# A change to a kernel

A Trainium2 kernel in raw Bass. Each change is traced through the code before it is run; then its result is given, and at the end why.

## The inputs

From the reference program:

~~~python
kernel_name = 'mk_conv_seq_d2_conv_nchw256_8379a1'
_drawn_inputs = setup_inputs
def setup_inputs(seed: int = 0):
    np.random.seed(seed)
    _w = jnp.asarray
    def _rec_inputs():
        import jax
        import jax.numpy as jnp
        _gk = jax.random.key(seed)
        x = -0.0002928 + 1 * jax.random.normal(jax.random.fold_in(_gk, 1), (4, 256, 64, 64), jnp.float32)
        return x
    x = _rec_inputs()
    def _L0_conv_setup():
        import jax, jax.numpy as jnp
        import numpy as np
        from jax import lax
        B, C, H, W = (4, 256, 64, 64)
        DN = ('NCHW', 'OIHW', 'NCHW')
        key = jax.random.key(seed)
        k1, k2, k3, k4, k5 = jax.random.split(key, 5)
        x = jax.random.normal(k1, (B, C, H, W), dtype=jnp.float32)
        w1 = jax.random.normal(k2, (128, C, 7, 7), dtype=jnp.float32) * 0.02
        b1 = jax.random.normal(k3, (128,), dtype=jnp.float32) * 0.02
        w2 = jax.random.normal(k4, (49, 128, 1, 1), dtype=jnp.float32) * 0.02
        b2 = jax.random.normal(k5, (49,), dtype=jnp.float32) * 0.02
        return {'x': x, 'w1': w1, 'b1': b1, 'w2': w2, 'b2': b2}
    _L0_conv_all = _L0_conv_setup()
    _L0_conv_in = {k: v for k, v in _L0_conv_all.items() if k in ('w1', 'b1', 'w2', 'b2', )}
    del _L0_conv_all
    def _L1_conv_setup():
        import jax, jax.numpy as jnp
        import numpy as np
        LN_EPS = 1e-05
        key = jax.random.key(seed)
        k0, k1, k2, k3, k4 = jax.random.split(key, 5)
        B_, F_, H_, T_ = (8, 256, 64, 512)
        S = 32
        x = jax.random.normal(k0, (B_, F_, H_, T_), dtype=jnp.float32)
        A = 0.1 * jax.random.normal(k1, (S, S), dtype=jnp.float32)
        Bvec = 0.1 * jax.random.normal(k2, (S,), dtype=jnp.float32)
        Cmat = 0.1 * jax.random.normal(k3, (S, F_), dtype=jnp.float32)
        D = 0.1 * jax.random.normal(k4, (F_,), dtype=jnp.float32)
        ln_w = jnp.ones((F_,), dtype=jnp.float32)
        ln_b = jnp.zeros((F_,), dtype=jnp.float32)
        return {'x': x, 'A': A, 'Bvec': Bvec, 'Cmat': Cmat, 'D': D, 'ln_w': ln_w, 'ln_b': ln_b}
    _L1_conv_all = _L1_conv_setup()
    _L1_conv_in = {k: v for k, v in _L1_conv_all.items() if k in ('A', 'Bvec', 'Cmat', 'D', 'ln_w', 'ln_b', )}
    del _L1_conv_all
    return {
        "x": x,
        "L0_conv_w1": _L0_conv_in["w1"],
        "L0_conv_b1": _L0_conv_in["b1"],
        "L0_conv_w2": _L0_conv_in["w2"],
        "L0_conv_b2": _L0_conv_in["b2"],
        "L1_conv_A": _L1_conv_in["A"],
        "L1_conv_Bvec": _L1_conv_in["Bvec"],
        "L1_conv_Cmat": _L1_conv_in["Cmat"],
        "L1_conv_D": _L1_conv_in["D"],
        "L1_conv_ln_w": _L1_conv_in["ln_w"],
        "L1_conv_ln_b": _L1_conv_in["ln_b"],
    }
def setup_inputs(seed=0):
    import zlib
    import numpy as np
    out = dict(_drawn_inputs(seed))
    spreads = {'L1_conv_ln_w': (1.0, 0.2), 'L1_conv_ln_b': (0.0, 0.1)}
    factors = {'L0_conv_b1': 8.0, 'L0_conv_b2': 3.067}
    for name, (base, spread) in spreads.items():
        noise = np.random.default_rng([zlib.crc32(name.encode()), seed]).standard_normal(out[name].shape)
        drawn = base * np.exp(spread * noise) if base else spread * noise
        out[name] = jnp.asarray(drawn.astype(out[name].dtype))
    for name, factor in factors.items():
        out[name] = (out[name] * factor).astype(out[name].dtype)
    return out
~~~

## The kernel

This version passes the check below. Parts that the changes do not touch are left out, as marked.

~~~python
from contextlib import ExitStack
import concourse.bass as bass
from concourse import mybir
F32 = mybir.dt.float32
F16 = mybir.dt.float16
U32 = mybir.dt.uint32
ALU = mybir.AluOpType
ACT = mybir.ActivationFunctionType
AX = mybir.AxisListType.X
ABSMAX = bass.bass_isa.ReduceOp.absmax
P = 128
BATCH, CH, HEIGHT, WIDTH = 4, 256, 64, 64
HALVES = CH // P
MID = 128
K7 = 7
TAPS = K7 * K7
REL = TAPS - 1
TA, TB = 32, 16
ROWS, COLS = HEIGHT // 2, WIDTH // 2
# ... lines 20 to 25 left out
BANK = 512
LO = 64
STATE = 32
# ... lines 29 to 47 left out
COMP_GROUPS = ((4, 6), (0, 2), (5, 3), (1,))
GROUPS = len(COMP_GROUPS)
# ... lines 50 to 52 left out
ROW_COPIES, ROW_SUMS = 5, 16
# ... lines 54 to 74 left out
SCAN_STEPS = 6
XM, XALL, B48 = 128, 256, 390
# ... lines 77 to 81 left out
def conv_seq_kernel(nc, x, w1, b1, w2, b2, A, Bvec, Cmat, D, ln_w, ln_b, out):
    with ExitStack() as ctx:
# ... lines 84 to 89 left out
        id32 = sb("id32", [P, P])
        id16 = sb("id16", [P, P], F16)
        sel = sb("sel", [P, len(SEL_TAPS), (BROWS + 4) * COLS], F16)
        ones = sb("ones", [P, P])
        eps = sb("eps", [P, 1])
        mask = sb("mask", [P, 1])
        W = sb("W", [P, SETS, BLOCK_STEPS, 2 * REL], F16)
        bias = sb("bias", [P, 1])
        winv = sb("winv", [P, 1])
        yc = sb("yc", [P, HALVES, WIDTH])
# ... lines 100 to 102 left out
        raw0 = sb("raw0", [P, HALVES, PROWS, WIDTH])
        R = [sb(f"R{i}", [P, BUFFER_WINS[i], HALVES, WIDTH]) for i in range(6)]
# ... lines 105 to 110 left out
        with ExitStack() as early:
# ... lines 112 to 115 left out
            w1raw = tmp("w1raw", [P, HALVES, P * TAPS])
            wc = tmp("wc", [P, K7, HALVES, K7 * REL])
            ut = tmp("ut", [P, 8, HALVES, K7 * REL])
            w2raw = tmp("w2raw", [TAPS, MID])
            w2t = tmp("w2t", [MID, LO])
            w2last = tmp("w2last", [MID, 1])
            b1col = tmp("b1col", [MID, 1])
            b2col = tmp("b2col", [P, 1])
            b2row = tmp("b2row", [1, TAPS])
            gmax = tmp("gmax", [P, HALVES * GROUPS])
            tops = tmp("tops", [P, HALVES + 1])
            mrow = tmp("mrow", [HALVES + 1, 1])
            mdiag = tmp("mdiag", [HALVES + 1, HALVES + 1])
            wsc = tmp("wsc", [P, 10])
            powA = tmp("powA", [STATE, 2, 2, STATE])
            states = tmp("states", [STATE, WIDTH])
            cm = tmp("cm", [STATE, CH])
            pst = ptmp("pst", [P, 2, BANK])
            pcomp = ptmp("pcomp", [P, 2, 2 * BANK])
            pprod = ptmp("pprod", [P, CHUNKS, BANK])
        raw1 = sb("raw1", [P, HALVES, PROWS, WIDTH])
# ... lines 137 to 141 left out
        tg = sb("tg", [P, HALVES, 16, WIDTH])
        o = sb("o", [P, 2, HALVES, 16, WIDTH])
        chs = sb("chs", [P, 2 * BANK])
        E = chs[:, 0:16 * TAPS].rearrange("p (i k) -> p i k", k=TAPS)
# ... lines 146 to 151 left out
        s_w2, s_scan_in, s_d_in = sem("w2_in"), sem("scan_in"), sem("d_in")
        s_bias_in = sem("biases_in")
        s_ident, s_sel, s_const, s_border = sem("ident_set"), sem("select_set"), sem("constants_set"), sem("borders_set")
        s_mask = sem("mask_set")
        s_b2z, s_w2t, s_w2s = sem("b2_cleared"), sem("w2_turned"), sem("w2t_copied")
        s_prod, s_pcopy = sem("products_ready"), sem("products_copied")
        s_comp, s_wcp, s_gmax = sem("composite_ready"), sem("composite_copied"), sem("product_maxima")
        s_xturn, s_xrow, s_xall = sem("maxima_turned"), sem("maxima_steps"), sem("maxima_all")
        s_wscale, s_u = sem("wscale_steps"), sem("row_sum_steps")
        w_high, w_low = sem("w_high"), sem("w_low")
        s_bsum, s_bias = sem("bias_summed"), sem("bias_steps")
        s_at, s_pow, s_powc = sem("a_turned"), sem("powers_ready"), sem("powers_copied")
        s_yc = sem("yc_ready")
# ... lines 165 to 167 left out
        amax_part, amax_all, scale_steps = sem("amax_part"), sem("amax_all"), sem("scale_steps")
# ... lines 169 to 186 left out
        def weight_source(s):
            which, i, scale, step = WEIGHT_SOURCE[s]
            src = (wc if which == "wc" else ut)[:, i].rearrange("p h (v k) -> p (h v) k", k=REL)
            return src, wsc[:, scale:scale + 1], step and ROW_SUMS + step
# ... lines 191 to 205 left out
        def comp_row(h, row):
            i = next(i for i, rows in enumerate(COMP_GROUPS) if row in rows)
            k0 = LO * COMP_GROUPS[i].index(row)
            return GROUPS * h + i, slot_rows(GROUPS * h + i)[:, :, k0:k0 + REL]
        unused = W[:].rearrange("p s b k -> p (s b k)").bitcast(F32)
        GN = P * K7
        products = lambda h, i: (unused[:, 4096:4096 + GROUPS * GN], w1raw[:, 0, 0:GROUPS * GN])[h][:, i * GN:i * GN + GN]
# ... lines 213 to 218 left out
        def _(sp):
# ... lines 220 to 230 left out
            sp.dma_start(w2raw[:, :], w2.rearrange("k m a b -> k (m a b)")).then_inc(s_w2, 16)
# ... lines 232 to 235 left out
            sp.wait_ge(s_comp, HALVES * GROUPS)
# ... lines 237 to 250 left out
        def _(pool):
            def amax(n, par):
                pool.wait_ge(amax_part, 2 * n + 2)
                nc.gpsimd.partition_all_reduce(aall[:, par, :], amx[:, par, :], P, ABSMAX).then_inc(amax_all, 1)
# ... lines 255 to 287 left out
                    amax(n + 1, 1 - par)
                    make_c1(n + 1, 1 - par)
                sum_rows(m, 0)
                sum_squares(m, 0)
                sum_rows(m, 1)
                if nxt:
                    make_c0(n + 1, 1 - par)
                sum_squares(m, 1)
            def border(rows):
                for r in (0, PAD + ROWS):
                    nc.gpsimd.memset(rows[:, :, r:r + PAD, :], 0.0).then_inc(s_border, 1)
            def constants():
                for n, t in enumerate((id32, id16)):
                    nc.gpsimd.memset(t[:, :], 0.0).then_inc(s_ident, 1)
                    pool.wait_ge(s_ident, 2 * n + 1)
                    nc.gpsimd.affine_select(out=t[:, :], in_=t[:, :], compare_op=ALU.not_equal, fill=1.0, base=0,
                                            pattern=[[-1, P]], channel_multiplier=1).then_inc(s_ident, 1)
                nc.gpsimd.memset(ones[:, :], 1.0 / CH).then_inc(s_const, 1)
                nc.gpsimd.memset(eps[:, :], LN_EPS).then_inc(s_const, 1)
                border(raw0)
            def selections():
                nc.gpsimd.memset(sel[:, :, :], 0.0).then_inc(s_sel, 1)
                for n, base in enumerate((0, -LO)):
                    pool.wait_ge(s_sel, 7 * n + 1)
                    for s, (v0, v1) in enumerate(SEL_TAPS):
                        v = sel[:, s, SEL_AT:SEL_AT + K7 * COLS].rearrange("p (u c) -> p u c", u=K7)[:, :, v0:v1]
                        nc.gpsimd.affine_select(out=v, in_=v, compare_op=ALU.not_equal, fill=1.0, base=base - v0,
                                                pattern=[[-K7, K7], [-1, v1 - v0]],
                                                channel_multiplier=1).then_inc(s_sel, 1)
            constants()
            selections()
            for h in range(HALVES):
                pool.wait_ge(first_in[h], 16)
            pool.wait_ge(s_border, 2)
            make_c1(0, 0)
            make_c0(0, 0)
            make_c2(0, 0)
            pool.wait_ge(s_comp, HALVES * GROUPS)
            border(raw1)
            nc.gpsimd.memset(HL[:].rearrange("p i k -> p (i k)").bitcast(U32), 0).then_inc(late_cleared, 1)
            nc.gpsimd.memset(AT[:].rearrange("p w r c -> p (w r c)").bitcast(U32), 0).then_inc(late_cleared, 1)
            make_w(0, 0)
            pool.wait_ge(s_border, 4)
            make_c1(1, 1)
            amax(1, 1)
            make_c0(1, 1)
            for n in range(1, UNITS - 1):
                unit(n, n % 2)
            unit(7, 1, nxt=False)
            for i in range(2):
                pool.wait_ge(o_made, 4 * (UNITS - 1) + 2)
                pool.wait_ge(var_done, 2 * (UNITS - 1))
                nc.gpsimd.tensor_tensor(chs[:, i * BANK:(i + 1) * BANK], quarter(o, i, 0), quarter(o, i, 1),
# ... lines 341 to 346 stand in the diff
                    if d % DSTEPS == 0:
# ... lines 348 to 353 stand in the diff
                            pe.wait_ge(z_step, ZSTEPS * n)
                        if b == 4:
                            pe.wait_ge(z_step, ZSTEPS * n + 3)
                        if b == 5:
                            pe.wait_ge(z_step, ZSTEPS * n + 4)
                    begun, left = set(), {(g, t): ROUNDS_LEFT[g, t] for g in (X, Y) for t in range(4)}
                    for g, t, kind, later in ROUNDS:
                        total, a, ws, t0 = BLOCKS[b][g]
                        k0, k1, low = STREAMS[kind]
                        h, v = (s + later) % HALVES, V_ORDER[(s + later) // HALVES]
                        c0, c1 = max(0, PAD - v), min(COLS, COLS + PAD - v)
                        left[g, t] -= 1
                        to = cv[TILE * t:TILE * t + k1 - k0, bank_of(n)[total], :]
                        ins = pe.matmul(to.rearrange("p (w t c) -> p w t c", w=2, c=COLS)[:, :, :, c0:c1],
                                        W[:, ws, h * K7 + v, k0:k1],
                                        slot(n, a)[:, low, :, t0:t0 + WIN, h, c0 + v - PAD:c1 + v - PAD],
                                        skip_group_check=True, tile_position=(0, TILE * t),
                                        start=(b == SUM_FIRST[total] and s == 0 and (g, t) not in begun),
                                        stop=(b == SUM_LAST[total] and s == BLOCK_STEPS - 2 and not left[g, t]))
                        begun.add((g, t))
                    if d % DSTEPS == DSTEPS - 1:
                        ins.then_inc(conv_done, 1)
            ROUNDS_LEFT = {(g, t): sum(1 for r in ROUNDS if r[:2] == (g, t)) for g in (X, Y) for t in range(4)}
            def turn_logits(m, w):
                if w == 0:
                    pe.wait_ge(z_step, ZSTEPS * m + ZSTEPS)
                    pe.wait_ge(xt_low, 8 * m + 8)
                else:
                    pe.wait_ge(soft, SOFT * m + 2)
                for t in range(WIN):
                    ins = pe.transpose(wk[:, t // 4, (t % 4) * P:(t % 4 + 1) * P],
                                       Z[:, w, t].rearrange("p k c -> p (k c)"), id32[:, :])
                ins.then_inc(lt_ready, 1)
            def turn_attention(m, g):
                pe.wait_ge(soft, SOFT * m + SOFT)
                pe.wait_ge(normed, 4 * m + 4)
                for t in range(4):
                    for w in range(2):
                        c = w * 4 * P + t * P
                        ins = pe.transpose(ms16[:, g, c:c + P], HL[:, w * WIN + 4 * g + t, :], id16[:, :])
                ins.then_inc(ht_ready, 1)
            def spread(m, r):
                if r == 0:
                    pe.wait_ge(at_copy, 2 * m + 2)
                if r >= 2:
                    pe.wait_ge(blo, 10 * m + r - 1)
                for c in range(COLS):
                    s = c + 1 if c < PAD else c - COLS + 7 if c >= COLS - PAD else 0
                    f = (BROWS - 1 - r) * COLS + COLS - 1 - c
                    ins = pe.matmul(wk[:, r % 2, c * TILES:(c + 1) * TILES].rearrange("p (w j) -> p w j", w=2),
                                    sel[:, s, f:f + P],
                                    AT[:, :, r:r + 29:4, c], start=True, stop=True)
                ins.then_inc(sel_done, 1)
            def apply(m, y):
                q, h, w = y // 4, y // 2 % 2, y % 2
                if y == 0:
                    pe.wait_ge(blo, 10 * m + 10)
                if y >= 2:
                    pe.wait_ge(xs_made, 8 * m + y - 1)
                begin = True
                for j in range(ROWS // 4):
                    r0, r1 = max(4 * j - PAD, 16 * q), min(4 * j + 4 + PAD, 16 * q + 16)
                    if r0 >= r1:
                        continue
                    for k, (xl, bl) in enumerate(((0, 0), (1, 0), (0, 1))):
                        ins = pe.matmul(wk[:, y % 2, (r0 - 16 * q) * COLS:(r1 - 16 * q) * COLS],
                                        XT[:, xl, 8 * w + j, h, :],
                                        band[:, bl, 8 * w + j, r0 - 4 * j + PAD:r1 - 4 * j + PAD, :]
                                        .rearrange("p r c -> p (r c)"),
                                        start=begin, stop=(k == 2 and r1 == 16 * q + 16 and 4 * j + 4 - PAD >= 16 * q + 13),
                                        skip_group_check=True)
                        begin = False
                ins.then_inc(y_done, 1)
            def mean(m, q):
                pe.wait_ge(os_made, 2 * m + q + 1)
                if q:
                    pe.wait_ge(normed, 4 * m + 6)
                for e in range(2):
                    ins = pe.matmul(ms[:, e, :], ones[:, :], chs[:, e * BANK:(e + 1) * BANK], start=True, stop=True)
                ins.then_inc(mean_done, 1)
            def variance(m, q):
                pe.wait_ge(ss_made, 2 * m + q + 1)
                pe.wait_ge(d_made, 4 * m + 2 * q + 2)
                for e in range(2):
# ... lines 438 to 443 stand in the diff
                    pe.wait_ge(xt_low, 8 * n + g - 1)
                for t in range(2):
                    for h in range(HALVES):
                        w, j = (2 * g + t) // 8, (2 * g + t) % 8
                        c = (t * HALVES + h) * P
                        rows = raw[par][:, h, PAD + 4 * j:PAD + 4 * j + 4, :].rearrange("p r w -> p (r w)")
                        ins = pe.transpose(wk[:, g % 2, c:c + P], rows[:, w:4 * WIDTH:2], id32[:, :])
                ins.then_inc(xt_done, 1)
            def unit(n, par):
                m = n - 1
                conv(n, 0, 3)
                if m:
                    variance(m - 1, 1)
                turn_logits(m, 0)
                conv(n, 3, 5)
                turn_logits(m, 1)
                conv(n, 5, 19)
                turn_attention(m, 0)
                turn_attention(m, 1)
                conv(n, 19, 21)
                spread(m, 0)
                spread(m, 1)
                conv(n, 21, 22)
                spread(m, 2)
                spread(m, 3)
                conv(n, 22, 24)
                spread(m, 4)
                conv(n, 24, 25)
                spread(m, 5)
                spread(m, 6)
                conv(n, 25, 26)
                spread(m, 7)
                spread(m, 8)
                conv(n, 26, 27)
                spread(m, 9)
                conv(n, 27, 30)
                apply(m, 0)
                apply(m, 1)
                apply(m, 2)
                apply(m, 3)
                conv(n, 30, 33)
                apply(m, 4)
                apply(m, 5)
                apply(m, 6)
                apply(m, 7)
                mean(m, 0)
                turn_x(n, par, 0)
                conv(n, 33, 37)
                turn_x(n, par, 1)
                turn_x(n, par, 2)
                conv(n, 37, 40)
                turn_x(n, par, 3)
                turn_x(n, par, 4)
                variance(m, 0)
                conv(n, 40, 45)
                turn_x(n, par, 5)
                turn_x(n, par, 6)
                mean(m, 1)
                turn_x(n, par, 7)
                conv(n, 45, 49)
            def scan_step(j):
                n = 1 << j
                pe.wait_ge(s_powc, 3 * j + 1)
                pe.matmul(pst[0:STATE, 0, 0:n], powA[:, j % 2, 1, :], states[:, 0:n], start=True, stop=True)
                pe.matmul(pst[0:STATE, 0, 64:96], powA[:, j % 2, 1, :], powA[:, j % 2, 0, :], start=True, stop=True)
                pe.matmul(pst[0:STATE, 0, 128:160], powA[:, j % 2, 0, :], powA[:, j % 2, 1, :],
                          start=True, stop=True).then_inc(s_pow, 1)
# ... lines 511 to 516 stand in the diff
                    if g:
                        pe.wait_ge(s_pcopy, CHUNKS * (g - 1) + a + 1)
                    for e, u in enumerate(COMP_GROUPS[i]):
                        ins = pe.matmul(pprod[LO * e:LO * e + LO, a, 0:LO * K7].rearrange("p (c v) -> p c v", v=K7),
                                        w2t[:, :], w1h[:, LO * a:LO * a + LO, u * K7:u * K7 + K7],
                                        tile_position=(0, LO * e), skip_group_check=True, start=True, stop=True)
                    ins.then_inc(s_prod, 1)
            def composite(g):
                h, i = g // GROUPS, g % GROUPS
                pe.wait_ge(s_pcopy, CHUNKS * (g + 1))
                if g >= 2:
                    pe.wait_ge(s_wcp, ROW_COPIES * ((g - 2) // GROUPS) + GROUP_COPIED[(g - 2) % GROUPS])
                    pe.wait_ge(s_u, ROW_SUMS * ((g - 2) // GROUPS) + GROUP_SUMMED[(g - 2) % GROUPS])
                k = LO * len(COMP_GROUPS[i])
                for v in range(K7):
                    last = pe.transpose(pcomp[:, g % 2, v * P:v * P + k],
# ... lines 533 to 581 stand in the diff
            conv(0, 3, 4, cold=True)
            conv(0, 4, 5, cold=True)
            conv(0, 5, 6, cold=True)
            conv(0, 6, 7, cold=True)
            conv(0, 7, 8, cold=True)
            conv(0, 8, 9, cold=True)
            conv(0, 9, 10, cold=True)
            conv(0, 10, 11, cold=True)
            conv(0, 11, 12, cold=True)
            conv(0, 12, 13, cold=True)
            conv(0, 13, 14, cold=True)
            conv(0, 14, 15, cold=True)
            conv(0, 15, 16, cold=True)
            turn_x(0, 0, 0, cold=True)
            conv(0, 16, 17, cold=True)
            conv(0, 17, 18, cold=True)
            conv(0, 18, 19, cold=True)
            conv(0, 19, 20, cold=True)
            turn_x(0, 0, 1, cold=True)
            conv(0, 20, 21, cold=True)
            conv(0, 21, 22, cold=True)
            conv(0, 22, 23, cold=True)
            conv(0, 23, 24, cold=True)
            turn_x(0, 0, 2, cold=True)
            conv(0, 24, 25, cold=True)
            conv(0, 25, 26, cold=True)
            conv(0, 26, 27, cold=True)
            conv(0, 27, 28, cold=True)
            turn_x(0, 0, 3, cold=True)
            conv(0, 28, 29, cold=True)
            conv(0, 29, 30, cold=True)
            conv(0, 30, 31, cold=True)
            conv(0, 31, 32, cold=True)
            turn_x(0, 0, 4, cold=True)
            conv(0, 32, 33, cold=True)
            conv(0, 33, 34, cold=True)
            conv(0, 34, 35, cold=True)
            conv(0, 35, 36, cold=True)
            turn_x(0, 0, 5, cold=True)
            conv(0, 36, 37, cold=True)
            conv(0, 37, 38, cold=True)
            conv(0, 38, 39, cold=True)
            conv(0, 39, 40, cold=True)
            turn_x(0, 0, 6, cold=True)
            conv(0, 40, 41, cold=True)
            conv(0, 41, 42, cold=True)
            conv(0, 42, 43, cold=True)
            conv(0, 43, 44, cold=True)
            turn_x(0, 0, 7, cold=True)
            conv(0, 44, 45, cold=True)
            conv(0, 45, 46, cold=True)
            conv(0, 46, 47, cold=True)
            conv(0, 47, 48, cold=True)
            conv(0, 48, 49, cold=True)
            pe.wait_ge(s_sel, 15)
            pe.wait_ge(s_const, 2)
            pe.wait_ge(late_cleared, 2)
            for n in range(1, UNITS):
                unit(n, n % 2)
            m = UNITS - 1
            variance(m - 1, 1)
            turn_logits(m, 0)
            turn_logits(m, 1)
            turn_attention(m, 0)
            turn_attention(m, 1)
            for r in range(BROWS):
                spread(m, r)
            def last_mean(i):
                if i < 2:
# ... lines 651 to 656 left out
                for k, part in enumerate(parts):
                    ins = pe.matmul(ms[:, i % 2, :], ones[:, :], part, start=(k == 0), stop=(k == len(parts) - 1))
                ins.then_inc(q_mean, 1)
            def last_variance(i):
# ... lines 661 to 663 left out
                for h in range(HALVES):
                    ins = pe.matmul(cv[:, i % 2, :], ones[:, :], square_of(i, h), start=(h == 0), stop=(h == 1))
# ... lines 666 to 678 left out
        def _(act):
# ... lines 680 to 701 left out
            def bound(n, par, h):
# ... lines 703 to 705 left out
                if h:
                    act.wait_ge(amax_part, 2 * n + 1)
                elif n >= 2:
                    act.wait_ge(ss_made, 2 * (n - 2))
                nc.scalar.activation(tg[:].rearrange("p h r w -> p (h r w)"),
                                     raw[par][:, h, PAD:PAD + ROWS, :].rearrange("p r w -> p (r w)"), ACT.Abs,
                                     accum_out=amx[:, par, h:h + 1]).then_inc(amax_part, 1)
# ... lines 713 to 716 left out
            def exponentials(m, first, last):
                act.wait_ge(soft, SOFT * m + 7)
                for i in range(first, last):
                    nc.scalar.activation(E[:, i, :], E[:, i, :], ACT.Exp, bias=st[:, 1, i:i + 1],
                                         accum_out=st[:, 2, i:i + 1]).then_inc(exp_done, 1)
            def attention_high(m):
                act.wait_ge(soft, SOFT * m + 10)
                nc.scalar.copy(HL[:, :, 0:TAPS], E[:, :, :]).then_inc(hl_hi, 1)
            def turned_attention(m, g):
                act.wait_ge(ht_ready, 2 * m + g + 1)
                nc.scalar.copy(AT[:, :, PAD + 16 * g:PAD + 16 * g + 16, :].rearrange("p w r c -> p w (r c)"),
                               ms16[:, g, :].rearrange("p (w f) -> p w f", w=2)).then_inc(at_copy, 1)
            def band_high(m, r):
                act.wait_ge(sel_done, 10 * m + r + 1)
                nc.scalar.copy(band[:, 0, :, r, :],
                               wk[:, r % 2, :].rearrange("p (c t) -> p t c", t=TILES)).then_inc(bhi, 1)
            def attended(m, par, y):
# ... lines 734 to 737 left out
                nc.scalar.activation(o[:, q, h, :, w:WIDTH:2], wk[:, y % 2, :].rearrange("p (r c) -> p r c", c=COLS),
# ... lines 739 to 751 left out
            def inverse_deviation(m, q):
                act.wait_ge(var_done, 2 * m + q + 1)
                if m == 0 and q == 0:
                    act.wait_ge(s_const, 2)
# ... lines 756 to 816 left out
                turned_x(n, par, 0)
                turned_x(n, par, 1)
                square(m, 0, 0)
                square(m, 0, 1)
                turned_x(n, par, 2)
                turned_x(n, par, 3)
                turned_x(n, par, 4)
                inverse_deviation(m, 0)
                scale_shift(m, 0, 0)
                if nxt:
                    v_high(n + 1, other, 1)
                turned_x(n, par, 5)
                scale_shift(m, 0, 1)
                turned_x(n, par, 6)
                square(m, 1, 0)
                square(m, 1, 1)
                turned_x(n, par, 7)
            def weights_high(first, last):
                if first == 0:
                    act.wait_ge(amax_part, 2)
                    act.wait_ge(s_wscale, 11)
                    act.wait_ge(s_comp, GROUPS)
                for s in PART_ORDER[first:last]:
                    src, scale, step = weight_source(s)
                    if step:
                        act.wait_ge(s_u, step)
                    else:
                        act.wait_ge(s_wcp, HALVES * ROW_COPIES)
                    nc.scalar.activation(W[:, s, :, 0:REL], src, ACT.Identity, scale=scale).then_inc(w_high, 1)
            act.dma_start(powA[:, 0, 0, :], A).then_inc(s_scan_in, 16)
            act.dma_start(states[:, 0:1], column(Bvec)).then_inc(s_scan_in, 16)
            act.dma_start(cm[:, :], Cmat).then_inc(s_scan_in, 16)
            for h in range(HALVES):
                act.dma_start(dcol[:, h:h + 1], column(D[h * P:(h + 1) * P])).then_inc(s_d_in, 16)
            act.dma_start(b1col[:, :], column(b1)).then_inc(s_bias_in, 16)
            act.dma_start(b2row[:, :], b2.rearrange("(o k) -> o k", o=1)).then_inc(s_bias_in, 16)
            act.wait_ge(s_b2z, 1)
            for p0, k0, k1 in ((0, 0, TA), (LO, TA, REL)):
                act.dma_start(b2col[p0:p0 + k1 - k0, :], column(b2[k0:k1])).then_inc(s_bias_in, 16)
            for dst, src in ((lnw, ln_w), (lnb, ln_b)):
                for h in range(HALVES):
                    act.dma_start(dst[:, h:h + 1], column(src[h * P:(h + 1) * P])).then_inc(o_free, 16)
            def copy_products(g):
                h, i = g // GROUPS, g % GROUPS
                k = LO * len(COMP_GROUPS[i])
                if g == GROUPS:
                    act.wait_ge(s_prod, GROUPS * CHUNKS)
                for a in range(CHUNKS):
                    act.wait_ge(s_prod, CHUNKS * g + a + 1)
                    nc.scalar.copy(products(h, i)[0:k, a * LO * K7:(a + 1) * LO * K7],
                                   pprod[0:k, a, 0:LO * K7]).then_inc(s_pcopy, 1)
            def copy_row(h, row):
# ... lines 869 to 874 stand in the diff
                nc.scalar.activation(states[:, n:2 * n], pst[0:STATE, 0, 0:n], ACT.Identity,
                                     bias=states[:, n - 1:n]).then_inc(s_powc, 1)
                nc.scalar.copy(powA[:, (j + 1) % 2, 0, :], pst[0:STATE, 0, 64:96]).then_inc(s_powc, 1)
                nc.scalar.copy(powA[:, (j + 1) % 2, 1, :], pst[0:STATE, 0, 128:160]).then_inc(s_powc, 1)
                act.wait_ge(s_powc, 3 * j + 4)
            def first_bound(h):
                act.wait_ge(first_in[h], 16)
# ... lines 882 to 910 stand in the diff
            copy_row(1, 1)
            weights_high(0, 1)
            v_high(0, 0, 0, cold=True)
            weights_high(1, 2)
            v_high(0, 0, 1, cold=True)
            weights_high(2, 3)
            weights_high(3, 4)
            weights_high(4, 5)
            weights_high(5, 6)
            weights_high(6, 7)
            weights_high(7, 8)
            weights_high(8, 9)
            weights_high(9, 10)
            v_high(0, 0, 2, cold=True)
            weights_high(10, 11)
            v_high(0, 0, 3, cold=True)
            v_high(0, 0, 4)
            v_high(0, 0, 5)
            weights_high(11, 12)
            weights_high(12, 13)
            turned_x(0, 0, 0)
            sum_1(0, 0)
            v_high(0, 0, 6)
            turned_x(0, 0, 1)
            v_high(0, 0, 7)
            turned_x(0, 0, 2)
            v_high(0, 0, 8)
            turned_x(0, 0, 3)
            bound(1, 1, 0)
            turned_x(0, 0, 4)
            bound(1, 1, 1)
            v_high(0, 0, 9)
            sum_2(0, 0)
            turned_x(0, 0, 5)
            v_high(0, 0, 10)
            turned_x(0, 0, 6)
            turned_x(0, 0, 7)
            v_high(1, 1, 0)
            v_high(1, 1, 1)
            act.wait_ge(late_cleared, 2)
            act.wait_ge(o_free, 64)
            act.preload_act_table_set("natural_log_exp_and_others")
            for n in range(1, UNITS - 1):
                unit(n, n % 2)
            unit(7, 1, nxt=False)
            m = UNITS - 1
            inverse_deviation(m - 1, 1)
            scale_shift(m - 1, 1, 0)
            scale_shift(m - 1, 1, 1)
            exponentials(m, 0, 16)
            attention_high(m)
            turned_attention(m, 0)
# ... lines 963 to 1005 left out
        def _(dve):
# ... lines 1007 to 1076 left out
            def scales(n, par):
                dve.wait_ge(amax_all, n + 1)
# ... lines 1079 to 1143 left out
            wide = lambda c: st[:, c, :].unsqueeze(2).broadcast_to([P, 16, TAPS])
            def gather_taps(m, w):
# ... lines 1146 to 1149 left out
                a = wk[:].rearrange("p b (t e k) -> p (b t) k e", e=P // TA, k=TA)[:, :, :, 0:2]
                nc.vector.tensor_reduce(dst[:, :, 0:TA], a, AX, ALU.add).then_inc(soft, 1)
                b = wk[:].rearrange("p b (t e k) -> p (b t) k e", e=P // TB, k=TB)[:, :, :, 4:8]
                nc.vector.tensor_reduce(dst[:, :, TA:REL], b, AX, ALU.add).then_inc(soft, 1)
            def softmax_shift(m):
                nc.vector.memset(E[:, :, REL:TAPS], 0.0).then_inc(soft, 1)
# ... lines 1156 to 1166 left out
            def attention_low(m):
                dve.wait_ge(hl_hi, m + 1)
                nc.vector.tensor_tensor(HL[:, :, LO:LO + TAPS], E[:, :, :], HL[:, :, 0:TAPS],
# ... lines 1170 to 1176 left out
            def gelu_args(m, q, h, nxt=True):
# ... lines 1178 to 1180 left out
                elif h == 0:
                    dve.wait_ge(ss_made, 2 * m)
                    if nxt:
                        dve.wait_ge(amax_part, 2 * m + 6)
                nc.vector.scalar_tensor_tensor(out=tg[:, h], in0=o[:, q, h], scalar=dcol[:, h:h + 1],
                                               in1=yc[:, h].unsqueeze(1).broadcast_to([P, 16, WIDTH]),
# ... lines 1187 to 1286 left out
            def product_maximum(g):
                h, i = g // GROUPS, g % GROUPS
                k = LO * len(COMP_GROUPS[i])
                dve.wait_ge(s_pcopy, CHUNKS * (g + 1))
                nc.vector.tensor_reduce(gmax[0:k, g:g + 1], products(h, i)[0:k, :], AX, ALU.max,
                                        apply_absolute_value=True).then_inc(s_gmax, 1)
            def product_maxima():
                dve.wait_ge(s_gmax, HALVES * GROUPS)
                nc.vector.tensor_reduce(tops[:, HALVES:HALVES + 1], gmax[:, :], AX, ALU.max).then_inc(s_gmax, 1)
            def add_row(h, out, product, factor, other, op, after):
                if after:
                    dve.wait_ge(s_u, ROW_SUMS * h + after)
                flat3 = lambda a: a.rearrange("p (v k) -> p v k", v=K7)
                nc.vector.scalar_tensor_tensor(out=flat3(out), in0=product, scalar=factor, in1=flat3(other), op0=ALU.mult,
                                               op1=op).then_inc(s_u, 1)
            def row_sums(h, row):
# ... lines 1303 to 1305 left out
                dve.wait_ge(s_wcp, ROW_COPIES * h + GROUP_COPIED[g % GROUPS])
# ... lines 1307 to 1327 left out
            def maximum_rows():
                dve.wait_ge(s_xturn, 1)
                nc.vector.tensor_reduce(mrow[:, 0:1], pst[0:HALVES + 1, 1, XM:XM + P], AX, ALU.max).then_inc(s_xrow, 1)
                dve.wait_ge(s_xrow, 1)
                nc.vector.tensor_scalar(mdiag[:, :], id32[0:HALVES + 1, 0:HALVES + 1], mrow[:, 0:1], None,
                                        ALU.mult).then_inc(s_xrow, 1)
            def x_maximum_all():
                dve.wait_ge(s_xall, 1)
                nc.vector.tensor_scalar(aall[:, 0, :], pst[:, 1, XALL:XALL + HALVES], float(CH), None,
                                        ALU.mult).then_inc(amax_all, 1)
            def weight_scales():
                dve.wait_ge(s_xall, 1)
                nc.vector.tensor_scalar(wsc[:, 0:1], pst[:, 1, XALL + HALVES:XALL + HALVES + 1], float(CH), 1e-30, ALU.mult,
# ... lines 1341 to 1352 left out
            def weights_low(first, last):
                for n, s in enumerate(PART_ORDER[first:last], start=first):
# ... lines 1355 to 1357 left out
                    for at, k0, k1 in ((LO, 0, TA), (REL, TA, REL)):
# ... lines 1359 to 1361 left out
            def relative_bias():
                dve.wait_ge(s_bsum, 1)
                nc.vector.memset(bias[:, :], 0.0).then_inc(s_bias, 1)
                nc.vector.scalar_tensor_tensor(out=b2col[:, :], in0=pst[:, 1, B48:B48 + 1], scalar=-float(CH),
                                               in1=b2col[:, :], op0=ALU.mult, op1=ALU.add).then_inc(s_bias, 1)
                dve.wait_ge(s_bias, 2)
                for p0, p1 in ((0, TA), (LO, LO + TB)):
                    nc.vector.tensor_tensor(bias[p0:p1, :], b2col[p0:p1, :], pst[p0:p1, 1, 0:1],
                                            ALU.add).then_inc(s_bias, 1)
                dve.wait_ge(s_bias, 4)
            def copy_yc():
                dve.wait_ge(s_yc, 1)
                nc.vector.tensor_copy(yc[:, :, :], pst[:, 0, 0:HALVES * WIDTH].rearrange(
# ... lines 1375 to 1378 left out
            dve.wait_ge(s_w2t, 1)
            nc.vector.tensor_copy(w2last[:, :], pst[:, 1, REL:TAPS]).then_inc(s_w2s, 1)
            nc.vector.memset(w2t[:, REL:LO], 0.0).then_inc(s_w2s, 1)
            nc.vector.memset(gmax[LO:P, :], 0.0).then_inc(s_w2s, 1)
            dve.wait_ge(s_w2s, 1)
            nc.vector.tensor_scalar(w2t[:, 0:REL], pst[:, 1, 0:REL], w2last[:, :], None,
                                    ALU.subtract).then_inc(s_w2s, 1)
# ... lines 1386 to 1528 left out
_OUT = (BATCH, CH, HEIGHT, WIDTH)
# ... lines 1530 to 1543 left out
~~~

## The check

Each version is built for the chip and then run in the instruction-level simulator with its race detector on. The run must end, and the outputs must be finite and agree with the reference within bounds. A version can fail by a data race, a semaphore race, a deadlock, NaN or inf, wrong values, a read of memory that it has not written, or a refusal by the build. The simulator fills memory that was never written with NaN and refuses most reads of bytes that still belong to an earlier tile. The race detector takes semaphore waits and drains, with what follows from them, as order. Queue order serves between TensorE's matmuls and transposes, except in the row-tile case below; on another engine it does not order a compute instruction's write after an earlier compute instruction's read, whatever the distance. It also counts as data races, when nothing orders them, two engines on one PSUM bank and 32-partition quadrant, reads included; two matmuls from different row tiles of one tiling mode into one bank and quadrant; and two Pool instructions in which different Q7 cores both read or both write the same 16 partitions, the cores being counted from each operand's start partition. A wait on an engine's compute instruction covers its earlier compute instructions. Most reads of SBUF or PSUM bytes last written under another tensor's name are refused, padding included.

## Change 1, to the kernel above

~~~diff
--- before.py
+++ after.py
@@ -341,6 +341,9 @@
                                         ALU.add).then_inc(q_sum, 1)
         @block.tensor
         def _(pe):
+            def startup_read():
+                pe.wait_ge(s_wcp, HALVES * ROW_COPIES)
+                pe.wait_ge(s_u, HALVES * ROW_SUMS)
             def conv(n, first, last, cold=False):
                 for d in range(first, last):
                     b, s = d // DSTEPS, 2 * (d % DSTEPS)
@@ -348,6 +351,8 @@
                         pe.wait_ge(vlo, ARRAYS * n + BLOCK_ARRAYS[b])
                         if cold:
                             pe.wait_ge(w_low, 2 * BLOCK_PARTS[b])
+                        if cold and b == 0:
+                            startup_read()
                         if b == 0 and n:
                             pe.wait_ge(z_step, ZSTEPS * n - 3)
                         if b == 2 and n:
@@ -438,6 +443,8 @@
                     ins = pe.matmul(ms[:, e, :], ones[:, :], chs[:, e * BANK:(e + 1) * BANK], start=True, stop=True)
                 ins.then_inc(var_done, 1)
             def turn_x(n, par, g, cold=False):
+                if cold and g == 0:
+                    startup_read()
                 if g < 2 and not cold:
                     pe.wait_ge(xs_made, 8 * n - 1 + g)
                 if g >= 2:
@@ -511,6 +518,7 @@
             def product(g):
                 h, i = g // GROUPS, g % GROUPS
                 if i == 0:
+                    pe.wait_ge(s_w2s, 4)
                     pe.wait_ge(s_w1[h], 16)
                 w1h = w1raw[:, h, :].rearrange("m (c t) -> m c t", t=TAPS)
                 for a in range(CHUNKS):
@@ -533,65 +541,62 @@
                                         products(h, i)[0:k, :].rearrange("p (c v) -> p v c", v=K7)[:, v, :],
                                         id32[0:k, 0:k])
                 last.then_inc(s_comp, 1)
-            pe.wait_ge(s_ident, 2)
-            pe.wait_ge(s_w2, 16)
-            pe.transpose(pst[:, 1, 0:TAPS], w2raw[:, :], id32[0:TAPS, 0:TAPS]).then_inc(s_w2t, 1)
-            pe.wait_ge(s_w2s, 4)
+            def turn_w2():
+                pe.wait_ge(s_ident, 2)
+                pe.wait_ge(s_w2, 16)
+                pe.transpose(pst[:, 1, 0:TAPS], w2raw[:, :], id32[0:TAPS, 0:TAPS]).then_inc(s_w2t, 1)
+            def turn_a():
+                pe.wait_ge(s_scan_in, 48)
+                pe.transpose(pst[0:STATE, 0, 0:STATE], powA[:, 0, 0, :], id32[0:STATE, 0:STATE]).then_inc(s_at, 1)
+            def turn_maxima():
+                pe.wait_ge(amax_part, 2)
+                pe.wait_ge(s_gmax, HALVES * GROUPS + 1)
+                pe.transpose(pst[0:HALVES + 1, 1, XM:XM + P], tops[:, :], id32[:, :]).then_inc(s_xturn, 1)
+            def spread_maxima():
+                pe.wait_ge(s_const, 1)
+                pe.wait_ge(s_xrow, 2)
+                pe.matmul(pst[:, 1, XALL:XALL + HALVES + 1], ones[0:HALVES + 1, :], mdiag[:, :], start=True,
+                          stop=True).then_inc(s_xall, 1)
+            def scan_outputs():
+                pe.wait_ge(s_powc, 3 * SCAN_STEPS + 1)
+                for h in range(HALVES):
+                    last = pe.matmul(pst[:, 0, h * WIDTH:(h + 1) * WIDTH], cm[:, h * P:(h + 1) * P], states[:, :],
+                                     start=True, stop=True)
+                last.then_inc(s_yc, 1)
+            def bias_products():
+                pe.wait_ge(s_bias_in, 64)
+                pe.wait_ge(amax_all, 1)
+                pe.matmul(pst[:, 1, B48:B48 + 1], ones[0:1, :], b2row[0:1, REL:TAPS], start=True, stop=True)
+                pe.matmul(pst[0:TA, 1, 0:1], w2t[:, 0:TA], b1col[:, :], start=True, stop=True)
+                pe.matmul(pst[LO:LO + TB, 1, 0:1], w2t[:, TA:REL], b1col[:, :], start=True, stop=True).then_inc(s_bsum, 1)
+            turn_w2()
             product(0)
+            turn_a()
             product(1)
             composite(0)
+            scan_step(0)
             product(2)
             composite(1)
+            scan_step(1)
             product(3)
-            pe.wait_ge(s_scan_in, 48)
-            pe.transpose(pst[0:STATE, 0, 0:STATE], powA[:, 0, 0, :], id32[0:STATE, 0:STATE]).then_inc(s_at, 1)
             composite(2)
+            scan_step(2)
             composite(3)
-            for j in range(SCAN_STEPS):
-                scan_step(j)
+            scan_step(3)
+            scan_step(4)
             product(4)
             product(5)
+            scan_step(5)
             composite(4)
             product(6)
+            composite(5)
             product(7)
-            composite(5)
-            pe.wait_ge(s_const, 1)
-            pe.wait_ge(amax_part, 2)
-            pe.wait_ge(s_gmax, HALVES * GROUPS + 1)
-            pe.transpose(pst[0:HALVES + 1, 1, XM:XM + P], tops[:, :], id32[:, :]).then_inc(s_xturn, 1)
+            turn_maxima()
             composite(6)
-            pe.wait_ge(s_xrow, 2)
-            pe.matmul(pst[:, 1, XALL:XALL + HALVES + 1], ones[0:HALVES + 1, :], mdiag[:, :], start=True,
-                      stop=True).then_inc(s_xall, 1)
             composite(7)
-            pe.wait_ge(s_powc, 3 * SCAN_STEPS + 1)
-            for h in range(HALVES):
-                last = pe.matmul(pst[:, 0, h * WIDTH:(h + 1) * WIDTH], cm[:, h * P:(h + 1) * P], states[:, :],
-                                 start=True, stop=True)
-            last.then_inc(s_yc, 1)
-            pe.wait_ge(s_bias_in, 64)
-            pe.wait_ge(amax_all, 1)
-            pe.matmul(pst[:, 1, B48:B48 + 1], ones[0:1, :], b2row[0:1, REL:TAPS], start=True, stop=True)
-            pe.matmul(pst[0:TA, 1, 0:1], w2t[:, 0:TA], b1col[:, :], start=True, stop=True)
-            pe.matmul(pst[LO:LO + TB, 1, 0:1], w2t[:, TA:REL], b1col[:, :], start=True, stop=True).then_inc(s_bsum, 1)
-            pe.wait_ge(s_wcp, HALVES * ROW_COPIES)
-            pe.wait_ge(s_u, HALVES * ROW_SUMS)
-            conv(0, 0, 1, cold=True)
-            conv(0, 1, 2, cold=True)
-            conv(0, 2, 3, cold=True)
-            conv(0, 3, 4, cold=True)
-            conv(0, 4, 5, cold=True)
-            conv(0, 5, 6, cold=True)
-            conv(0, 6, 7, cold=True)
-            conv(0, 7, 8, cold=True)
-            conv(0, 8, 9, cold=True)
-            conv(0, 9, 10, cold=True)
-            conv(0, 10, 11, cold=True)
-            conv(0, 11, 12, cold=True)
-            conv(0, 12, 13, cold=True)
-            conv(0, 13, 14, cold=True)
-            conv(0, 14, 15, cold=True)
-            conv(0, 15, 16, cold=True)
+            spread_maxima()
+            scan_outputs()
+            bias_products()
             turn_x(0, 0, 0, cold=True)
             conv(0, 16, 17, cold=True)
             conv(0, 17, 18, cold=True)
@@ -869,6 +874,9 @@
                 g, turned = comp_row(h, row)
                 act.wait_ge(s_comp, g + 1)
                 nc.scalar.copy(wc[:, row, h, :].rearrange("p (v k) -> p v k", v=K7), turned).then_inc(s_wcp, 1)
+            def copy_a():
+                act.wait_ge(s_at, 1)
+                nc.scalar.copy(powA[:, 0, 1, :], pst[0:STATE, 0, 0:STATE]).then_inc(s_powc, 1)
             def scan_copies(j):
                 n = 1 << j
                 act.wait_ge(s_pow, j + 1)
@@ -882,29 +890,28 @@
                 nc.scalar.activation(unused[:, h * 2048:(h + 1) * 2048], raw0[:, h, PAD:PAD + ROWS, :].rearrange(
                     "p r w -> p (r w)"), ACT.Abs, accum_out=tops[:, h:h + 1]).then_inc(amax_part, 1)
             copy_products(0)
+            copy_a()
             copy_products(1)
             copy_row(0, 4)
             copy_row(0, 6)
+            scan_copies(0)
             copy_products(2)
             copy_row(0, 0)
+            scan_copies(1)
             copy_products(3)
             copy_row(0, 3)
+            scan_copies(2)
             copy_row(0, 1)
-            act.wait_ge(s_at, 1)
-            nc.scalar.copy(powA[:, 0, 1, :], pst[0:STATE, 0, 0:STATE]).then_inc(s_powc, 1)
+            scan_copies(3)
             first_bound(0)
-            scan_copies(0)
-            scan_copies(1)
-            scan_copies(2)
-            scan_copies(3)
             scan_copies(4)
-            scan_copies(5)
             copy_products(4)
             copy_products(5)
+            scan_copies(5)
+            copy_row(1, 4)
+            copy_row(1, 6)
             copy_products(6)
             copy_products(7)
-            copy_row(1, 4)
-            copy_row(1, 6)
             first_bound(1)
             copy_row(1, 0)
             copy_row(1, 3)
~~~

### Trace

1. Hunks in order.
 - PE gains `startup_read`, which waits on `s_wcp` and `s_u`.
 - `conv` calls it when cold, b == 0 and d % DSTEPS == 0.
 - `turn_x` calls it when cold and g == 0.
 - `product` waits `s_w2s` 4 at i == 0.
 - The PE startup becomes helpers in a new order. They touch `pst` banks 0 and 1, `pprod`, `pcomp`, `s_at`, `s_pow`, `s_xturn`, `s_xall`, `s_yc`, `s_bsum`. The sixteen calls `conv(0, 0, 1, cold=True)` to `conv(0, 15, 16, cold=True)` are on minus lines.
 - ACT gains `copy_a`.
 - ACT interleaves `copy_a` and `scan_copies` with product and row copies, and puts `copy_row(1, 4)` and `copy_row(1, 6)` before `copy_products(6)`.

2. `product`'s moved wait. `turn_w2` increments `s_w2t`; DVE then makes w2last, the two memsets and the subtraction, four increments of `s_w2s`. `product(0)` waits for 4 before reading `w2t`. This closes.

3. `turn_a` and the scan. `turn_a` writes `pst[0:STATE, 0, 0:STATE]`, bank 0, while DVE's w2 work is in bank 1. ACT's `copy_a` waits `s_at` 1 and brings `s_powc` to 1. `scan_step(0)` waits 3*0+1 = 1, so its overwrite of bank 0 follows the copy. `scan_step(1)` waits 4, which `scan_copies(0)` gives; `scan_step(5)` waits 16, given by `scan_copies(4)`; `scan_outputs` waits 19, given by `scan_copies(5)`. No race in bank 0.

4. Does the startup interleaving lock PE and ACT?
 - `product(1)` needs `s_pcopy` from `copy_products(0)`, ACT's first call.
 - `product(2)` needs `copy_products(1)`, behind `copy_a`, whose `s_at` was issued earlier.
 - ACT's `copy_row(0, 4)` needs `s_comp` 1, from `composite(0)`, which needs only `copy_products(0)`.
 - `scan_step(1)` comes after `product(2)`; `product(3)` needs `copy_products(2)`, behind `scan_copies(0)`, whose `s_pow` 1 is already issued.
 - Middle: `copy_products(4)` waits `s_prod` 8, met by products 0 to 3. `product(5)` needs it, and it sits behind `scan_copies(4)`, whose `s_pow` 5 PE issued before `product(4)`.
 - Last: `copy_row(1, 4)` needs `s_comp` 5. `composite(4)` needs `s_pcopy` 10, given before it. `product(7)` needs `copy_products(6)`, behind that row copy, so it proceeds. `turn_maxima` needs `amax_part` 2 from `first_bound(1)`, after `copy_products(7)`, which needs only `product(7)`.
 PE against ACT has no cycle.

5. DVE in that order. `spread_maxima` now follows `composite(7)`, which waits on `s_u` for group 5. If DVE's `x_maximum_all` stood before those sums, `s_xall` would never come. The DVE call order is left out, so this stays undecided. The same holds for `composite(5)` against `product(7)`.

6. Are the sixteen conv calls placed elsewhere? The last hunk lines on PE are `bias_products()`, then the context `turn_x(0, 0, 0, cold=True)`, `conv(0, 16, 17, cold=True)`. The new side counts 62 lines: 3 context, 28 of helpers, 28 calls, 3 context. That matches the header, and no added line holds a `conv`. The printed listing after that continues at 17. Unit 0 therefore starts at d = 16.

7. Trace d = 16. `s = 2 * (d % DSTEPS)` with the last s at BLOCK_STEPS - 2, and `h, v = (s + later) % HALVES, V_ORDER[...]` over 2 halves and 7 columns, give BLOCK_STEPS = 14 and DSTEPS = 7 (49 steps, 7 blocks). Then b = 2 and d % 7 = 2. The guard `if d % DSTEPS == 0` is false, so none of `pe.wait_ge(vlo, ...)`, `pe.wait_ge(w_low, 2 * BLOCK_PARTS[b])` and `startup_read` runs in `conv`. The first guarded step is d = 21.

8. What does d = 16 read? It reads `W[:, ws, h * K7 + v, k0:k1]` and `slot(n, a)`. ACT writes W in `weights_high` with increments of `w_high`; DVE adds the low parts behind `w_low`; the slots come from `v_high` and their low halves behind `vlo`. Does any earlier PE wait cover these?
 - `s_wcp` 10 ends at `copy_row(1, 1)`, which ACT issues before `weights_high(0, 1)`.
 - `s_u` 32 covers DVE row sums, the inputs of the weights.
 - `amax_all` 1 covers `x_maximum_all`.
 - `turn_x(0, 0, 0)` adds only `startup_read`.
 None follows the writes of `W` parts 4 and 5, which d = 16 reads. ACT still has `weights_high` parts and `v_high(0, 0, i)` ahead of it. PE reads and ACT/DVE writes of the same bytes of `W` have nothing between them. The Trainium skill's architecture page says engines run in parallel and are ordered only through semaphores, and calls unsynced access to the same memory a real hazard. Data race, whichever side is first.

9. Other effects. `conv_done` misses d = 6 and d = 13, so unit 0 gives 5 increments instead of 7. `turn_logits(0, 0)` in unit 1 waits for all of `z_step` after `conv(1, 0, 3)`, which adds none, so a hang there at the latest is likely; the DVE waits are left out. Sums started in blocks 0 and 2 also lose their `start` matmul. All of these are met at or after the unguarded read.

10. Weighing. The interleaving of products, scan and copies closes between PE and ACT. The dropped blocks 0, 1 and the head of block 2 do not: they took away the waits for weights and slots. The unordered read at d = 16 lies ahead of the missing `conv_done` counts; a hang is the close rival. The forecast is a data race on W.

Verdict before the run: it fails with a data race (chance of passing: 2 in 100).

### Result

The version failed with a data race.

~~~text
RaceCondition: Single-core race (core 0)
READ(W) without proper synchronization with prior op WRITE(W) which is Activation instruction #67, but this READ is only synchronized with Activation instructions through #64.
Prior Instruction I-12704 : ACT Activation wait:S[row_sum_steps]>=23 out=[dt.float16@W_set+5376:[[17472, 128], [96, 14], [1, 48]]] in=[dt.float32@ut_set+2688:[[5376, 128], [1, 672]], 0, dt.float32@wsc_set+6:[[10, 128], [1, 1]], 0] func=ActivationFunctionType.Identity  update:S[w_high]++1
Current Instruction I-567 :  PE Matmult out=[dt.float32@cv_set+1026:[[2048, 32], [32, 16], [1, 30]]] in=[dt.float16@V0_set:[[2304, 128], [576, 2], [64, 8], [1, 30]], dt.float16@W_set+5472:[[17472, 128], [1, 32]]] start_tensor_calc=False stop_tensor_calc=False tile_size=(128, 32) tile_position=(0, 0) 
~~~

## Trying a fix

Step 8 found this fault: I-567 is PE's matmul on `W` at d = 16, and I-12704, Activation #67, is a `weights_high` write. PE's waits reach only Activation #64. The dropped `conv(0, 0, 1, cold=True)` to `conv(0, 15, 16, cold=True)` must return after `bias_products()`.

~~~diff
--- before.py
+++ after.py
@@ -598,4 +598,5 @@
             scan_outputs()
             bias_products()
+            conv(0, 0, 16, cold=True)
             turn_x(0, 0, 0, cold=True)
             conv(0, 16, 17, cold=True)
~~~

One call over d = 0 to 15 emits what the sixteen calls did. Its guards at 0, 7 and 14 restore `startup_read`, `vlo` and `w_low` before the block reads, the `start` matmuls, and the two missing `conv_done` counts. PE had already passed `spread_maxima` and `bias_products` in the failing run, which speaks against the deadlock left open in step 5. The remaining risk is a fault in the later units that the race hid. Chance of passing: 92 in 100.

The patched version passed the check.

The run confirms that the restored steps close the race on `W`, and that the regrouped startup ends with right values, which settles the order left open in step 5; the patched version was not run on a chip. The patch cures the fault and keeps the helpers and the interleaving. One call over d = 0 to 15 runs the loop body that sixteen calls would. No overlap the change asked for is given up.

## Why change 1 failed

The deciding rule is that the simulator's check takes only semaphore waits and drains, with what follows from them, as order between engines; the Trainium skill's architecture page says that engines are ordered only through semaphores. Before the change, the guarded steps d = 0, 7 and 14 protected the read, the last of them with the `vlo` and `w_low` waits of block 2. A chip could read stale weights, and the missing blocks, `start` matmuls and `conv_done` increments would spoil the run anyway (not run).

The trace in hindsight. The forecast before the first run was right, and for the real cause. Steps 6 to 8 decided it. Step 5 rested on the left-out DVE order; the patched version has the same PE and ACT interleaving, so its completion settles that doubt. The second faults of step 9 (five `conv_done` increments where seven are due, lost `start` matmuls) are absent from the patched version, where d = 0 to 15 are back. The hang in step 9 was not run.

To carry over. When a startup sequence is regrouped into helpers, account for the work of every removed call on the added side, where one call may stand for several, and see whether a removed call was the only one to reach a wait guarded by a loop index, here `if d % DSTEPS == 0`.
